# A change to a kernel

A Trainium2 kernel in raw Bass for eight cores. Each change is traced through the code before it is run; then its result is given, and at the end why.

## The inputs

From the reference program:

~~~python
kernel_name = 'mk_sandwich_d2_jaxref_1024_82a218'
~~~

The reference program's inputs, by name, type and shape, before any split over the cores:

~~~text
L0_attn_x: float32 [16, 2048, 1024]
L0_attn_ln1_w: float32 [1024]
L0_attn_ln1_b: float32 [1024]
L0_attn_ln2_w: float32 [1024]
L0_attn_ln2_b: float32 [1024]
L0_attn_time_decay: float32 [1024]
L0_attn_time_first: float32 [1024]
L0_attn_time_mix_k: float32 [1, 1, 1024]
L0_attn_time_mix_v: float32 [1, 1, 1024]
L0_attn_time_mix_r: float32 [1, 1, 1024]
L0_attn_w_key: float32 [1024, 1024]
L0_attn_w_value: float32 [1024, 1024]
L0_attn_w_recept: float32 [1024, 1024]
L0_attn_w_output: float32 [1024, 1024]
L0_attn_f_time_mix_k: float32 [1, 1, 1024]
L0_attn_f_time_mix_r: float32 [1, 1, 1024]
L0_attn_f_w_key: float32 [1024, 4096]
L0_attn_f_w_recept: float32 [1024, 1024]
L0_attn_f_w_value: float32 [4096, 1024]
L0_ffn_W_r: float32 [1024, 1024]
L0_ffn_W_k: float32 [1024, 1024]
L0_ffn_W_v: float32 [1024, 1024]
L0_ffn_mu_r: float32 [1024]
L0_ffn_mu_k: float32 [1024]
L1_attn_w_qkv: float32 [1024, 3072]
L1_attn_w_out: float32 [1024, 1024]
L1_ffn_W_r: float32 [1024, 1024]
L1_ffn_W_k: float32 [1024, 1024]
L1_ffn_W_v: float32 [1024, 1024]
L1_ffn_mu_r: float32 [1024]
L1_ffn_mu_k: float32 [1024]
~~~

## The kernel

This version passes the check below. Parts that the changes do not touch are left out, as marked.

~~~python
import contextlib
import numpy as np
import concourse.bass as bass
import concourse.mybir as mybir
F32 = mybir.dt.float32
BF16 = mybir.dt.bfloat16
AF = mybir.ActivationFunctionType
ALU = mybir.AluOpType
D = 1024
EPS = 1e-5
class Signal:
    def __init__(self, nc, stack, name):
        self.h = stack.enter_context(nc.semaphore(name))
        self.n = 0
        self.b = 0
    def up(self, by=1):
        self.n += by
        return self.h
class Tables:
    def __init__(self):
        self.now = None
    def use(self, a, name):
        if self.now != name:
            a.preload_act_table_set(name)
            self.now = name
class Signals:
    NAMES = (
        "ident",
        "w_ld0", "w_ld1", "w_ld2", "w_ld3", "w_cast", "prm",
        "x_ld0", "x_ld1", "c_ld0", "c_ld1", "r_ld",
        "st0", "st1", "st2", "st3",
        "bn", "var", "std", "lnr", "ybf", "tp", "yt", "aff",
# ... lines 33 to 39 stand in the diff
        self.every = [Signal(nc, stack, n) for n in self.NAMES]
        for n, s in zip(self.NAMES, self.every):
            self.__setattr__(n, s)
    def new_stage(self):
        for s in self.every:
            s.b = s.n
        return [(s.h, s.n) for s in self.every if s.n > 0]
def stage_entry(e, stand):
    for h, n in stand:
        e.wait_ge(h, n)
def ln_vector(v, S, xs, st, ag, ve, nb, k):
    nt = len(xs)
    for i, x in enumerate(xs):
        v.bn_stats(st[:, 12 * i:12 * i + 6], x[:, 0:512]).then_inc(S.bn.up(), 1)
        v.bn_stats(st[:, 12 * i + 6:12 * i + 12], x[:, 512:1024]).then_inc(S.bn.up(), 1)
    v.wait_ge(S.bn.h, S.bn.n)
    for i in range(nt):
        v.bn_aggr(ag[:, 2 * i:2 * i + 2], st[:, 12 * i:12 * i + 12]).then_inc(S.bn.up(), 1)
    v.wait_ge(S.bn.h, S.bn.n)
    v.tensor_scalar(ve, ag[:, 1:2 * nt:2], EPS, None, ALU.add).then_inc(S.var.up(), 1)
    v.wait_ge(S.std.h, S.std.b + k + 1)
    v.reciprocal(ve, ve).then_inc(S.bn.up(), 1)
    v.wait_ge(S.bn.h, S.bn.n)
    v.scalar_tensor_tensor(nb, ag[:, 0:2 * nt:2], -1.0, ve, ALU.mult, ALU.mult).then_inc(S.lnr.up(), 1)
def ln_root(a, S, ve, k):
    S.tables.use(a, "sqrt_and_others")
    a.wait_ge(S.var.h, S.var.b + k + 1)
    a.activation(ve, ve, AF.Sqrt).then_inc(S.std.up(), 1)
    a.wait_ge(S.lnr.h, S.lnr.b + k + 1)
def rows(ap):
    return ap.rearrange("(r p) c -> r p c", p=128)
def stats_rows(v, S, x, st, i):
    v.bn_stats(st[:, 12 * i:12 * i + 6], x[0]).then_inc(S.bn.up(), 1)
    v.bn_stats(st[:, 12 * i + 6:12 * i + 12], x[1]).then_inc(S.bn.up(), 1)
def stats_end(v, S, st, ag, nm, nt):
    v.wait_ge(S.bn.h, S.bn.n)
    for i in range(nt):
        v.bn_aggr(ag[:, 2 * i:2 * i + 2], st[:, 12 * i:12 * i + 12]).then_inc(S.bn.up(), 1)
    v.wait_ge(S.bn.h, S.bn.n)
    v.tensor_scalar(nm, ag[:, 0:2 * nt:2], -1.0, None, ALU.mult).then_inc(S.var.up(), 1)
def stats_vector(v, S, xs, st, ag, nm, k):
    nt = len(xs)
    if k >= 2:
        v.wait_ge(S.std.h, S.std.b + (2 + nt) * (k - 1))
    for i, x in enumerate(xs):
        stats_rows(v, S, x, st, i)
    stats_end(v, S, st, ag, nm, nt)
def stats_scalar(a, S, ag, nm, ve, nb, eps, nt, k):
# ... lines 88 to 91 left out
    a.activation(ve, ve, AF.Exp, scale=-0.5).then_inc(S.std.up(), 1)
# ... lines 93 to 96 left out
def halves(x):
    return (x[:, 0:512], x[:, 512:1024])
MEM0 = 16800
def stage_mixer(nc, block, S, ident, x_in, mT, w_key, w_value, w_recept, prm_d):
    stand = S.new_stage()
    mem = contextlib.ExitStack()
    CH = 256
    NCH = 8
    def sb(name, shape, dt):
        return mem.enter_context(nc.sbuf_tensor("A" + name, shape, dt))
    wts = [sb(n, [128, 8, 1024], BF16) for n in ("wk", "wv", "wr")]
    wk, wv, wr = wts
    prm = sb("prm", [128, 8, 8], F32)
    eu8 = sb("eu8", [128, 8], F32)
    dk8 = sb("dk8", [128, 8], F32)
    yT = sb("yT", [128, 8, 2049], BF16)
    ybf = sb("ybf", [128, 4, 1024], BF16)
    xt = sb("xt", [128, 2, 4, 1024], F32)
    st = sb("st", [128, 2, 48], F32)
    ag = sb("ag", [128, 2, 8], F32)
    ve = sb("ve", [128, 2, 4], F32)
    nb = sb("nb", [128, 2, 4], F32)
    diff = sb("diff", [128, CH], BF16)
    mix = sb("mix", [128, 2, 8, CH], BF16)
# ... lines 121 to 129 left out
    pT = [mem.enter_context(nc.psum_tensor(f"ApT{i}", [128, 8, 128], BF16)) for i in range(2)]
    pM = [mem.enter_context(nc.psum_tensor(f"ApM{i}", [128, 512], F32)) for i in range(4)]
    mem.close()
    x_rows = rows(x_in)
    m_rows = mT.rearrange("(a p) t -> a p t", p=128)
    xld = (S.x_ld0, S.x_ld1)
# ... lines 136 to 369 left out
def stage_wout(nc, block, S, x_in, mT, z_out, w_output):
    stand = S.new_stage()
    mem = contextlib.ExitStack()
    def sb(name, shape, dt):
        return mem.enter_context(nc.sbuf_tensor("F" + name, shape, dt))
    wo = sb("wo", [128, 8, 1024], BF16)
    mTc = sb("mTc", [128, 2, 8, 512], BF16)
    xt = sb("xt", [128, 2, 4, 1024], F32)
    zt = sb("zt", [128, 2, 4, 1024], F32)
    st = sb("st", [128, 2, 48], F32)
    ag = sb("ag", [128, 2, 8], F32)
    ve = sb("ve", [128, 2, 4], F32)
    nb = sb("nb", [128, 2, 4], F32)
    pA = [mem.enter_context(nc.psum_tensor(f"FpA{i}", [128, 512], F32)) for i in range(2)]
    mem.close()
    x_rows, z_rows = rows(x_in), rows(z_out)
    m_rows = mT.rearrange("(a p) t -> p a t", p=128)
    xld = (S.x_ld0, S.x_ld1)
    mld = (S.c_ld0, S.c_ld1)
    zst = (S.st0, S.st1)
    def sync(e):
        stage_entry(e, stand)
        def load(u):
# ... lines 393 to 400 left out
        for u in range(8):
            if u < 7:
                load(u + 1)
            for i in range(4):
                e.wait_ge(S.res.h, S.res.b + u * 8 + 2 * i + 2)
                e.dma_start(out=z_rows[u * 4 + i], in_=zt[:, u % 2, i, :]).then_inc(zst[u % 2].up(16), 16)
        e.wait_ge(zst[0].h, zst[0].n)
        e.wait_ge(zst[1].h, zst[1].n)
    def vector(v):
        stage_entry(v, stand)
        for u in range(8):
            pr = u % 2
            v.wait_ge(xld[pr].h, xld[pr].b + 64 * (u // 2 + 1))
            ln_vector(v, S, [xt[:, pr, i, :] for i in range(4)], st[:, pr], ag[:, pr], ve[:, pr], nb[:, pr], u)
            for g in range(8):
                mt, nh = g // 2, g % 2
                v.wait_ge(S.r_ps.h, S.r_ps.b + u * 8 + g + 1)
                v.wait_ge(S.ybf.h, S.ybf.b + u * 4 + mt + 1)
                zz = zt[:, pr, mt, nh * 512:nh * 512 + 512]
                v.tensor_add(zz, zz, pA[g % 2][:]).then_inc(S.res.up(), 1)
    def scalar(a):
        stage_entry(a, stand)
        for u in range(8):
# ... lines 424 to 427 left out
            for i in range(4):
                a.activation(zt[:, pr, i, :], xt[:, pr, i, :], AF.Identity, bias=nb[:, pr, i:i + 1],
                             scale=ve[:, pr, i:i + 1]).then_inc(S.ybf.up(), 1)
    def gpsimd(g):
        stage_entry(g, stand)
        for j in range(8):
            g.dma_start(out=wo[:, j, :], in_=w_output[j * 128:j * 128 + 128, :]).then_inc(S.p_ld0.up(16), 16)
    def tensor(t):
        stage_entry(t, stand)
        t.wait_ge(S.p_ld0.h, S.p_ld0.b + 8 * 16)
        for u in range(8):
            pr = u % 2
            t.wait_ge(mld[pr].h, mld[pr].b + 16 * (u // 2 + 1))
            for g in range(8):
                mt, nh = g // 2, g % 2
                if u * 8 + g >= 2:
                    t.wait_ge(S.res.h, S.res.b + u * 8 + g - 1)
                for dt in range(8):
                    ins = t.matmul(pA[g % 2][:], mTc[:, pr, dt, mt * 128:mt * 128 + 128],
                                   wo[:, dt, nh * 512:nh * 512 + 512], start=(dt == 0), stop=(dt == 7))
                ins.then_inc(S.r_ps.up(), 1)
    block.sync(sync)
    block.vector(vector)
# ... lines 451 to 719 stand in the diff
    block.scalar(scalar)
    block.gpsimd(gpsimd)
    block.tensor(tensor)
class CmixMem:
    def __init__(self, nc, P, w_at):
        def at(name, off, shape, dt):
            return nc.alloc_sbuf_tensor_at(P + name, shape, dt, offset=MEM0 + off)
        self.w = [at(n, off, [128, 8, 1024], BF16) for n, off in zip(("wr", "wk", "wv"), w_at)]
        self.mixk = at("mixk", 32768, [128, 2, 8, 512], BF16)
        self.mixr = at("mixr", 49152, [128, 8, 512], BF16)
        self.act = at("act", 57344, [128, 8, 512], BF16)
        self.sr = at("sr", 81920, [128, 4, 1024], F32)
        self.outf = at("outf", 98304, [128, 4, 1024], F32)
        self.xt = at("xt", 114688, [128, 4, 1024], F32)
        self.ybf = at("ybf", 180736, [128, 4, 1024], BF16)
        self.yT = at("yT", 188928, [128, 8, 513], BF16)
        self.diff = at("diff", 197152, [128, 2, 512], BF16)
        self.xr = at("xr", 199200, [128, 2, 1024], F32)
        self.st = at("st", 207392, [128, 2, 48], F32)
        self.ag = at("ag", 207776, [128, 2, 8], F32)
        self.nm = at("nm", 207840, [128, 2, 4], F32)
        self.ve = at("ve", 207872, [128, 2, 4], F32)
        self.nb = at("nb", 207904, [128, 2, 4], F32)
        self.mur = at("mur", 207936, [128, 8], F32)
        self.muk = at("muk", 207968, [128, 8], F32)
# ... lines 745 to 754 stand in the diff
    pT = [mem.enter_context(nc.psum_tensor(P + f"pT{i}", [128, 8, 128], BF16)) for i in range(2)]
    pG = [mem.enter_context(nc.psum_tensor(P + f"pG{i}", [128, 512], F32)) for i in range(3)]
    pK = [mem.enter_context(nc.psum_tensor(P + f"pK{i}", [128, 512], F32)) for i in range(3)]
    mem.close()
    wr, wk, wv = M.w
    x_rows, o_rows = rows(x_in), rows(x_out)
    xld = (S.c_ld0, S.c_ld1)
    NS = 8
    norms = ["in0", "in1"]
    for p in range(NS):
        if p + 2 < NS:
            norms.append(f"in{p + 2}")
        norms.append(f"out{p}")
    def sync(e):
        stage_entry(e, stand)
        e.dma_start(out=M.mur[:], in_=mu_d[0]).then_inc(S.prm.up(16), 16)
        e.dma_start(out=M.muk[:], in_=mu_d[1]).then_inc(S.prm.up(16), 16)
        def load(q):
            if q > 0:
                e.wait_ge(S.ybf.h, S.ybf.b + 4 * q)
            for i in range(4):
                e.dma_start(out=M.xt[:, i, :], in_=x_rows[q * 4 + i]).then_inc(S.x_ld0.up(16), 16)
        def again(q, i):
            r = q * 4 + i
            if r >= 2:
                e.wait_ge(S.res.h, S.res.b + r - 1)
            e.dma_start(out=M.xr[:, i % 2, :], in_=x_rows[r]).then_inc(xld[i % 2].up(16), 16)
        def store(q, i):
            e.wait_ge(S.res.h, S.res.b + q * 4 + i + 1)
            e.dma_start(out=o_rows[q * 4 + i], in_=M.outf[:, i, :]).then_inc(S.st0.up(16), 16)
# ... lines 785 to 798 left out
        e.wait_ge(S.st0.h, S.st0.n)
    def vector(v):
        stage_entry(v, stand)
        v.memset(M.zero[:], 0.0).then_inc(S.step.up(), 1)
        v.memset(M.eps[:], EPS).then_inc(S.step.up(), 1)
        def norm_in(q):
            k = norms.index(f"in{q}")
            v.wait_ge(S.x_ld0.h, S.x_ld0.b + 64 * (q + 1))
            stats_vector(v, S, [halves(M.xt[:, i, :]) for i in range(4)], M.st[:, k % 2], M.ag[:, k % 2],
                         M.nm[:, k % 2], k)
        def mixes(q, cb):
# ... lines 810 to 827 left out
        for cb in range(8):
            mixes(0, cb)
        for p in range(NS):
            if p + 2 < NS:
                norm_in(p + 2)
            for dt in range(8):
# ... lines 834 to 836 left out
                ru = M.relu[:, dt % 2, :]
# ... lines 838 to 842 left out
            for g in range(8):
                mt, nh = g // 2, g % 2
# ... lines 845 to 860 left out
        def root(name):
            k = norms.index(name)
            a.wait_ge(S.ybf.h, S.ybf.n)
            a.wait_ge(S.oln.h, S.oln.n)
            ve, nb = M.ve[:, k % 2], M.nb[:, k % 2]
            stats_scalar(a, S, M.ag[:, k % 2], M.nm[:, k % 2], ve, nb, M.eps, 4, k)
            return ve, nb
        def norm_in(q):
            ve, nb = root(f"in{q}")
            if q > 0:
                a.wait_ge(S.tp.h, S.tp.b + 8 * q)
            for i in range(4):
                a.activation(M.ybf[:, i, :], M.xt[:, i, :], AF.Identity, bias=nb[:, i:i + 1],
                             scale=ve[:, i:i + 1]).then_inc(S.ybf.up(), 1)
# ... lines 875 to 910 left out
        ve, nb = root(f"out{NS - 1}")
        for i in range(4):
            out(i, ve, nb)
    def gpsimd(g):
        stage_entry(g, stand)
        prefetch(g)
        for r in range(4 * NS):
            i = r % 4
            g.wait_ge(S.oln.h, S.oln.b + r + 1)
            g.wait_ge(xld[i % 2].h, xld[i % 2].b + 16 * (r // 2 + 1))
            g.tensor_add(M.outf[:, i, :], M.outf[:, i, :], M.xr[:, i % 2, :]).then_inc(S.res.up(), 1)
# ... lines 922 to 984 left out
        def at(name, off, shape, dt):
            return nc.alloc_sbuf_tensor_at("L" + name, shape, dt, offset=MEM0 + off)
# ... lines 987 to 990 left out
        self.xt = at("xt", 98816, [128, 2, 4, 1024], F32)
        self.wqkv = at("wqkv", 131584, [128, 8, 3072], BF16)
# ... lines 993 to 997 left out
        self.yT = at("yT", 180736, [128, 2, 8, 512], BF16)
        self.wout = at("wout", 180736, [128, 8, 1024], BF16)
        self.ybf = at("ybf", 197120, [128, 4, 1024], BF16)
        self.oL = at("oL", 197120, [128, 2, 1024], BF16)
        self.dsb = at("dsb", 201216, [128, 2, 512], F32)
        self.st = at("st", 205312, [128, 2, 48], F32)
        self.ag = at("ag", 205696, [128, 2, 8], F32)
        self.ve = at("ve", 205760, [128, 2, 4], F32)
        self.nb = at("nb", 205792, [128, 2, 4], F32)
        self.nm = at("nm", 205824, [128, 2, 4], F32)
        self.eps = at("eps", 205856, [128, 1], F32)
# ... lines 1009 to 1011 left out
def load_wqkv(g, S, M, wqkv_d):
    for part, sig in ((1024, S.p_ld0), (0, S.p_ld1), (2048, S.p_ld2)):
        for a in range(8):
            g.dma_start(out=M.wqkv[:, a, part:part + 1024],
                        in_=wqkv_d[a * 128:a * 128 + 128, part:part + 1024]).then_inc(sig.up(16), 16)
def stage_qkv(nc, block, S, ident, s, M, x_in):
    stand = S.new_stage()
    mem = contextlib.ExitStack()
    N = f"L{s}"
    pT = [mem.enter_context(nc.psum_tensor(N + f"pT{i}", [128, 8, 128], BF16)) for i in range(2)]
    pQ = [mem.enter_context(nc.psum_tensor(N + f"pQ{i}", [128, 512], F32)) for i in range(6)]
    mem.close()
    x_rows = x_in.rearrange("(s i g) d -> s g i d", s=2, g=4)
    xld = (S.x_ld0, S.x_ld1)
    wld = (S.p_ld0, S.p_ld1, S.p_ld2)
    xt, ybf, yT = M.xt, M.ybf, M.yT
    st, ag, nm, ve, nb = M.st, M.ag, M.nm, M.ve, M.nb
    def sync(e):
        stage_entry(e, stand)
        for g in range(4):
            if g >= 2:
                e.wait_ge(S.ybf.h, S.ybf.b + 4 * (g - 1))
            for i in range(4):
                e.dma_start(out=xt[:, g % 2, i, :],
                            in_=x_rows[s, g, i * 128:i * 128 + 128, :]).then_inc(xld[g % 2].up(16), 16)
# ... lines 1037 to 1070 left out
        def turned(g):
            for cb in range(8):
                a.wait_ge(S.tp.h, S.tp.b + g * 8 + cb + 1)
                a.copy(yT[:, g % 2, cb, :],
                       pT[cb % 2][:, 0:4, :].rearrange("p a q -> p (a q)")).then_inc(S.yt.up(), 1)
# ... lines 1076 to 1135 left out
def stage_attn(nc, block, S, ident, s, M, x_in, x_out, wout_d, prefetch):
    stand = S.new_stage()
    mem = contextlib.ExitStack()
    N = f"L{s}D"
    psc = [mem.enter_context(nc.psum_tensor(N + f"psc{i}", [128, 2, 512], F32)) for i in range(2)]
    poR = [mem.enter_context(nc.psum_tensor(N + f"poR{i}", [128, 512], F32)) for i in range(2)]
    poD = [mem.enter_context(nc.psum_tensor(N + f"poD{i}", [128, 512], F32)) for i in range(2)]
# ... lines 1143 to 1145 left out
    x_rows = x_in.rearrange("(s i g) d -> s g i d", s=2, g=4)
    o_rows = x_out.rearrange("(s i g) d -> s g i d", s=2, g=4)
# ... lines 1148 to 1151 left out
    xld = (S.x_ld0, S.x_ld1, S.c_ld0, S.c_ld1)
    ost = (S.o_st0, S.o_st1, S.o_st2, S.o_st3)
# ... lines 1154 to 1198 left out
        def turned(p):
            it, hp = pairs[p]
            for kind in range(2):
                v.wait_ge(S.ot.h, S.ot.b + 2 * p + kind + 1)
                to = M.odg[:, it % 2, kind, :, hp * 130:hp * 130 + 130].rearrange("p i (b c) -> p b i c", c=65)
                v.tensor_copy(to, poB[kind][:, 0:528].rearrange("p (b i c) -> p b i c", b=2, c=66)[:, :, :, 0:65]
                              ).then_inc(S.og.up(), 1)
# ... lines 1206 to 1215 left out
        for p, (it, hp) in enumerate(pairs):
# ... lines 1217 to 1242 left out
        for it in range(4):
# ... lines 1244 to 1267 left out
        for it in range(4):
# ... lines 1269 to 1286 left out
        for it in range(4):
# ... lines 1288 to 1297 left out
    def tensor(t):
# ... lines 1299 to 1330 left out
        def values(n):
# ... lines 1332 to 1334 left out
            po = poD if j < 4 else poR
# ... lines 1336 to 1349 left out
        def turn(p):
# ... lines 1351 to 1375 left out
        def turn4(it):
            for cb in range(8):
# ... lines 1378 to 1382 left out
                else:
                    t.wait_ge(S.yt.h, S.yt.b + q // 8 * 4 + q % 8 - 4 + 1)
                for ib in range(4):
                    t.wait_ge(S.o3.h, S.o3.b + (it * 4 + ib) * 2 + 2)
                    ins = t.transpose(poB[cb % 2][:, ib * 128:ib * 128 + 128],
                                      M.osum[:, it * 4 + ib, cb * 128:cb * 128 + 128], ident[:])
                ins.then_inc(S.tp.up(), 1)
        turn4(0)
        t.wait_ge(S.p_ld3.h, S.p_ld3.n)
        for it in range(4):
            t.wait_ge(S.aff.h, S.aff.b + it * 4 + 4)
            t.wait_ge(S.yt.h, S.yt.b + it * 4 + 4)
            for mt in range(4):
# ... lines 1396 to 1398 left out
                if r >= 3:
                    t.wait_ge(S.oln.h, S.oln.b + 2 * (r - 2))
# ... lines 1401 to 1404 left out
                ins.then_inc(S.r_ps.up(), 1)
# ... lines 1406 to 1411 left out
def _ap(nc, n, sh, dt=F32, kind="ExternalInput"):
    return nc.dram_tensor(n, sh, dt, kind=kind).ap()
def build_fused():
    nc = bass.Bass("TRN2", target_bir_lowering=False)
    x_in = _ap(nc, "x_in", [4096, 1024])
# ... lines 1417 to 1419 left out
    p1p = [_ap(nc, n, [128, 8]) for n in ("ln1w", "ln1b", "tmk", "tmv", "tmr", "td", "tf")]
    wo = _ap(nc, "wo", [1024, 1024])
    fwk = _ap(nc, "fwk", [1024, 4096])
    frc = _ap(nc, "frc", [1024, 1024])
    fwv = _ap(nc, "fwv", [4096, 1024])
    p2p = [_ap(nc, n, [128, 8]) for n in ("ln2w", "ln2b", "ftmk", "ftmr")]
    g_w = [_ap(nc, n, [1024, 1024]) for n in ("g_wrT", "g_wkT", "g_wvT")]
    g_mu = [_ap(nc, n, [128, 8]) for n in ("g_mur", "g_muk")]
    h_w = [_ap(nc, n, [1024, 1024]) for n in ("h_wrT", "h_wkT", "h_wvT")]
    h_mu = [_ap(nc, n, [128, 8]) for n in ("h_mur", "h_muk")]
    wqkv = _ap(nc, "wqkv", [1024, 3072])
    wout = _ap(nc, "wout", [1024, 1024])
# ... lines 1432 to 1438 stand in the diff
    x3 = _ap(nc, "x3", [4096, 1024], F32, kind="Internal")
    stack = contextlib.ExitStack()
    S = Signals(nc, stack)
    ident = stack.enter_context(nc.sbuf_tensor("ident", [128, 128], BF16))
    with nc.Block() as block:
        @block.gpsimd
        def _(g):
            g.memset(ident[:], 0.0).then_inc(S.ident.up(), 1)
            g.wait_ge(S.ident.h, 1)
            g.affine_select(out=ident[:], in_=ident[:], compare_op=ALU.not_equal, fill=1.0, base=0,
# ... lines 1449 to 1463 stand in the diff
                       (lambda g: load_cmix(g, S, H, h_w)) if s else (lambda g: load_wqkv(g, S, M, wqkv)))
        stage_cmix(nc, block, S, ident, "H", H, x3, out, h_w, h_mu, lambda g: None)
    stack.close()
    return nc
def _pack8(v):
    return np.ascontiguousarray(np.asarray(v, np.float32).reshape(8, 128).T)
def _cc(a):
    return np.ascontiguousarray(np.asarray(a, np.float32))
def kernel(**inp):
    NCORES = 8
    x = np.asarray(inp["L0_attn_x"], np.float32)
# ... lines 1475 to 1506 left out
    res = run_bass_kernel_spmd(
# ... lines 1508 to 1512 left out
~~~

## The check

Each version is built for the chip and then run in the instruction-level simulator with its race detector on. The run must end, and the outputs must be finite and agree with the reference within bounds. A version can fail by a data race, a semaphore race, a deadlock, NaN or inf, wrong values, a read of memory that it has not written, or a refusal by the build. The simulator fills memory that was never written with NaN and refuses most reads of bytes that still belong to an earlier tile.

## Change 1, to the kernel above

~~~diff
--- before.py
+++ after.py
@@ -33,7 +33,8 @@
         "dif", "mix", "k_ps", "k_ev", "v_ps", "v_ev", "r_ps", "r_ev",
         "rl", "act", "omul", "oln", "res", "step",
         "scan", "den", "rden", "mt",
-        "vt", "vaug", "vdil", "p_ld0", "p_ld1", "p_ld2", "p_ld3", "p_ld4", "p_ld5", "p_ld6", "p_ld7", "o_st0", "o_st1", "o_st2", "o_st3", "po_d", "sc", "pt", "po", "ob", "ot", "og", "scl", "ol", "o3",
+        "vt", "vaug", "vdil", "p_ld0", "p_ld1", "p_ld2", "p_ld3", "p_ld4", "p_ld5", "p_ld6", "p_ld7", "p_ld8", "p_ld9", "p_ld10", "p_ld11", "p_ld12", "p_ld13",
+        "z_ld0", "z_ld1", "a_ld0", "a_ld1", "o_st0", "o_st1", "o_st2", "o_st3", "po_d", "sc", "pt", "po", "ob", "ot", "og", "scl", "ol", "o3",
     )
     def __init__(self, nc, stack):
         self.tables = Tables()
@@ -451,269 +452,336 @@
     block.scalar(scalar)
     block.gpsimd(gpsimd)
     block.tensor(tensor)
-def stage_fkey(nc, block, S, ident, z_in, actT, srf, fwk_d, frc_d, prm_d):
+class FfnMem:
+    def __init__(self, nc):
+        def at(name, off, shape, dt):
+            return nc.alloc_sbuf_tensor_at("F" + name, shape, dt, offset=MEM0 + off)
+        self.fk = at("fk", 0, [128, 8, 4096], BF16)
+        self.fr = at("fr", 65536, [128, 8, 1024], BF16)
+        self.fv = at("fv", 81920, [128, 32, 1024], BF16)
+        self.actb = at("actb", 139264, [128, 3, 4, 512], BF16)
+        self.xt = at("xt", 151552, [128, 4, 1024], F32)
+        self.yT = at("yT", 167936, [128, 8, 513], BF16)
+        self.mixk = at("mixk", 176160, [128, 8, 512], BF16)
+        self.ybf = at("ybf", 184352, [128, 4, 1024], BF16)
+        self.diff = at("diff", 192544, [128, 2, 512], BF16)
+        self.mixr = at("mixr", 194592, [128, 8, 512], BF16)
+        self.srfb = at("srfb", 202784, [128, 2, 1024], BF16)
+        self.st = at("st", 206880, [128, 2, 48], F32)
+        self.ag = at("ag", 207264, [128, 2, 8], F32)
+        self.nm = at("nm", 207328, [128, 2, 4], F32)
+        self.ve = at("ve", 207360, [128, 2, 4], F32)
+        self.nb = at("nb", 207392, [128, 2, 4], F32)
+        self.prm = at("prm", 207424, [128, 4, 8], F32)
+        self.zero = at("zero", 207552, [128, 8], BF16)
+        self.eps = at("eps", 207584, [128, 1], F32)
+        self.relu = at("relu", 207616, [128, 2, 512], F32)
+        self.actc = at("actc", 0, [128, 2, 8, 2048], BF16)
+        self.zc = at("zc", 151552, [128, 2, 4, 1024], F32)
+        self.xr = at("xr", 184352, [128, 2, 1024], F32)
+        self.gate = at("gate", 192544, [128, 2, 512], F32)
+        self.srfc = at("srfc", 196640, [128, 4, 1024], BF16)
+def load_ffn(g, S, M, fk_d, fr_d, fv_d):
+    for c, sig in enumerate((S.p_ld7, S.p_ld8, S.p_ld9, S.p_ld10)):
+        for a in range(8):
+            g.dma_start(out=M.fk[:, a, c * 1024:c * 1024 + 1024],
+                        in_=fk_d[a * 128:a * 128 + 128, c * 1024:c * 1024 + 1024]).then_inc(sig.up(16), 16)
+    for a in range(8):
+        g.dma_start(out=M.fr[:, a, :], in_=fr_d[a * 128:a * 128 + 128, :]).then_inc(S.p_ld11.up(16), 16)
+    for a in range(28):
+        g.dma_start(out=M.fv[:, a, :], in_=fv_d[a * 128:a * 128 + 128, :]).then_inc(S.p_ld12.up(16), 16)
+def stage_ffn(nc, block, S, ident, M, x_in, z_in, x_out, act_d, srf_d, fk_d, fr_d, fv_d, prm_d, next_wv, next_rest):
     stand = S.new_stage()
     mem = contextlib.ExitStack()
-    def sb(name, shape, dt):
-        return mem.enter_context(nc.sbuf_tensor("F" + name, shape, dt))
-    fwk = sb("fwk", [128, 8, 4096], BF16)
-    frc = sb("frc", [128, 8, 1024], BF16)
-    prm = sb("prm", [128, 4, 8], F32)
-    yT = sb("yT", [128, 8, 2049], BF16)
-    ybf = sb("ybf", [128, 4, 1024], BF16)
-    xt = sb("xt2", [128, 2, 4, 1024], F32)
-    st = sb("st2", [128, 2, 48], F32)
-    ag = sb("ag2", [128, 2, 8], F32)
-    ve = sb("ve2", [128, 2, 4], F32)
-    nb = sb("nb2", [128, 2, 4], F32)
-    diff = sb("diff", [128, 512], BF16)
-    mix = sb("mix", [128, 8, 512], BF16)
-    actb = sb("actb", [128, 2, 512], BF16)
-    srfb = sb("srfb", [128, 4, 1024], BF16)
-    relu = sb("relu", [128, 512], F32)
     pT = [mem.enter_context(nc.psum_tensor(f"FpT{i}", [128, 8, 128], BF16)) for i in range(2)]
-    pB = [mem.enter_context(nc.psum_tensor(f"FpB{i}", [128, 512], F32)) for i in range(2)]
+    pK = [mem.enter_context(nc.psum_tensor(f"FpK{i}", [128, 512], F32)) for i in range(4)]
+    pR = [mem.enter_context(nc.psum_tensor(f"FpR{i}", [128, 512], F32)) for i in range(2)]
     mem.close()
-    z_rows, srf_rows = rows(z_in), rows(srf)
-    a_rows = actT.rearrange("(a p) t -> a p t", p=128)
-    xld = (S.x_ld0, S.x_ld1)
-    ast = (S.st0, S.st1)
-    def wblock(j):
-        if j < 32:
-            return fwk[:, j // 4, (j % 4) * 1024:(j % 4) * 1024 + 1024]
-        return frc[:, j - 32, :]
+    z_rows, x_rows, o_rows = rows(z_in), rows(x_in), rows(x_out)
+    s_rows = srf_d.rearrange("(u r p) c -> u p r c", r=4, p=128)
+    a_blk = act_d.rearrange("(u g p) t -> u g p t", g=8, p=128)
+    ast = (S.st0, S.st1, S.st2)
+    xld = (S.c_ld0, S.c_ld1)
+    zld = (S.z_ld0, S.z_ld1)
+    ald = (S.a_ld0, S.a_ld1)
+    ost = (S.o_st0, S.o_st1)
+    NS = 8
+    TURN = 24
+    def act_out(n):
+        return [(ast[s].h, ast[s].b + 16 * ((n - s + 2) // 3)) for s in range(3) if n > s]
     def sync(e):
         stage_entry(e, stand)
+        def load(q):
+            if q > 0:
+                e.wait_ge(S.ybf.h, S.ybf.b + 4 * q)
+            for i in range(4):
+                e.dma_start(out=M.xt[:, i, :], in_=z_rows[q * 4 + i]).then_inc(S.x_ld0.up(16), 16)
+        def put(n):
+            e.wait_ge(S.act.h, S.act.b + 4 * n + 4)
+            e.dma_start(out=a_blk[n // 8, n % 8], in_=M.actb[:, n % 3].rearrange("p a t -> p (a t)")
+                        ).then_inc(ast[n % 3].up(16), 16)
+        load(0)
         for j, p in enumerate(prm_d):
-            e.dma_start(out=prm[:, j, :], in_=p).then_inc(S.prm.up(16), 16)
-        for s in range(2):
-            for slab in range(4):
-                q = s * 4 + slab
-                if q >= 2:
-                    e.wait_ge(S.ybf.h, S.ybf.b + (q - 1) * 4)
-                for i in range(4):
-                    e.dma_start(out=xt[:, slab % 2, i, :],
-                                in_=z_rows[s * 16 + slab * 4 + i]).then_inc(xld[slab % 2].up(16), 16)
-            for ch in range(4):
-                c = s * 4 + ch
-                for ft in range(32):
-                    e.wait_ge(S.act.h, S.act.b + c * 32 + ft + 1)
-                    e.dma_start(out=a_rows[ft][:, c * 512:c * 512 + 512],
-                                in_=actb[:, ft % 2, :]).then_inc(ast[ft % 2].up(16), 16)
-                for i in range(4):
-                    e.wait_ge(S.r_ev.h, S.r_ev.b + c * 8 + 2 * i + 2)
-                    e.dma_start(out=srf_rows[c * 4 + i], in_=srfb[:, i, :]).then_inc(S.st2.up(16), 16)
-        e.wait_ge(ast[0].h, ast[0].n)
-        e.wait_ge(ast[1].h, ast[1].n)
-        e.wait_ge(S.st2.h, S.st2.n)
-    def vector(v):
-        stage_entry(v, stand)
-        v.wait_ge(S.prm.h, S.prm.b + 64)
-        def mixes(off, j):
-            for cb in range(8):
-                v.wait_ge(S.mix.h, S.mix.n)
-                v.tensor_sub(diff[:], yT[:, cb, 1 + off:513 + off], yT[:, cb, off:512 + off]).then_inc(S.dif.up(), 1)
-                v.wait_ge(S.dif.h, S.dif.n)
-                v.scalar_tensor_tensor(mix[:, cb, :], diff[:], prm[:, j, cb:cb + 1], yT[:, cb, off:512 + off],
-                                       ALU.mult, ALU.add).then_inc(S.mix.up(), 1)
-        for s in range(2):
-            v.wait_ge(S.mix.h, S.mix.n)
-            v.memset(yT[:, :, 0:1], 0.0).then_inc(S.dif.up(), 1)
-            for slab in range(4):
-                pr = slab % 2
-                q = s * 4 + slab
-                v.wait_ge(xld[pr].h, xld[pr].b + 64 * (q // 2 + 1))
-                ln_vector(v, S, [xt[:, pr, i, :] for i in range(4)], st[:, pr], ag[:, pr], ve[:, pr], nb[:, pr], q)
-            v.wait_ge(S.yt.h, S.yt.b + (s * 4 + 4) * 8)
-            for cb in range(8):
-                v.tensor_scalar(yT[:, cb, 1:2049], yT[:, cb, 1:2049], prm[:, 0, cb:cb + 1], prm[:, 1, cb:cb + 1],
-                                ALU.mult, ALU.add).then_inc(S.aff.up(), 1)
-            v.wait_ge(S.aff.h, S.aff.n)
-            v.wait_ge(S.dif.h, S.dif.n)
-            for ch in range(4):
-                c = s * 4 + ch
-                if c > 0:
-                    v.wait_ge(S.r_ps.h, S.r_ps.b + c * 8)
-                mixes(ch * 512, 2)
-                for ft in range(32):
-                    i = c * 32 + ft
-                    v.wait_ge(S.k_ps.h, S.k_ps.b + i + 1)
-                    v.wait_ge(S.act.h, S.act.n)
-                    v.tensor_scalar_max(relu[:], pB[ft % 2][:], 0.0).then_inc(S.rl.up(), 1)
-                    if i >= 2:
-                        v.wait_ge(ast[ft % 2].h, ast[ft % 2].b + 16 * (i // 2))
-                    v.wait_ge(S.rl.h, S.rl.n)
-                    v.tensor_mul(actb[:, ft % 2, :], relu[:], relu[:]).then_inc(S.act.up(), 1)
-                mixes(ch * 512, 3)
-    def scalar(a):
-        stage_entry(a, stand)
-        for s in range(2):
-            for slab in range(4):
-                pr = slab % 2
-                q = s * 4 + slab
-                ln_root(a, S, ve[:, pr], q)
-                if q > 0:
-                    a.wait_ge(S.tp.h, S.tp.b + q * 8)
-                for i in range(4):
-                    a.activation(ybf[:, i, :], xt[:, pr, i, :], AF.Identity, bias=nb[:, pr, i:i + 1],
-                                 scale=ve[:, pr, i:i + 1]).then_inc(S.ybf.up(), 1)
-                if slab == 0 and s > 0:
-                    a.wait_ge(S.mix.h, S.mix.b + s * 64)
-                for cb in range(8):
-                    a.wait_ge(S.tp.h, S.tp.b + q * 8 + cb + 1)
-                    a.copy(yT[:, cb, 1 + slab * 512:513 + slab * 512],
-                           pT[cb % 2][:, 0:4, :].rearrange("p a q -> p (a q)")).then_inc(S.yt.up(), 1)
-            for ch in range(4):
-                c = s * 4 + ch
-                if c > 0:
-                    a.wait_ge(S.st2.h, S.st2.b + 64 * c)
-                for g in range(8):
-                    mt, nh = g // 2, g % 2
-                    a.wait_ge(S.r_ps.h, S.r_ps.b + c * 8 + g + 1)
-                    S.tables.use(a, "sigmoid_and_others")
-                    a.activation(srfb[:, mt, nh * 512:nh * 512 + 512], pB[g % 2][:],
-                                 AF.Sigmoid).then_inc(S.r_ev.up(), 1)
-    def gpsimd(g):
-        stage_entry(g, stand)
-        for j in range(40):
-            src = (fwk_d[j // 4 * 128:j // 4 * 128 + 128, (j % 4) * 1024:(j % 4) * 1024 + 1024] if j < 32
-                   else frc_d[(j - 32) * 128:(j - 32) * 128 + 128, :])
-            g.dma_start(out=wblock(j), in_=src).then_inc(S.p_ld0.up(16), 16)
-    def tensor(t):
-        stage_entry(t, stand)
-        t.wait_ge(S.p_ld0.h, S.p_ld0.b + 40 * 16)
-        for s in range(2):
-            for slab in range(4):
-                q = s * 4 + slab
-                for cb in range(8):
-                    if q * 8 + cb >= 2:
-                        t.wait_ge(S.yt.h, S.yt.b + q * 8 + cb - 1)
-                    for i in range(4):
-                        if cb == 0:
-                            t.wait_ge(S.ybf.h, S.ybf.b + q * 4 + i + 1)
-                        ins = t.transpose(pT[cb % 2][:, i, :], ybf[:, i, cb * 128:cb * 128 + 128], ident[:])
-                    ins.then_inc(S.tp.up(), 1)
-            for ch in range(4):
-                c = s * 4 + ch
-                for ft in range(32):
-                    if ft >= 2:
-                        t.wait_ge(S.rl.h, S.rl.b + c * 32 + ft - 1)
-                    elif c > 0:
-                        t.wait_ge(S.r_ev.h, S.r_ev.b + c * 8 - 1 + ft)
-                    for ct in range(8):
-                        if ft == 0:
-                            t.wait_ge(S.mix.h, S.mix.b + c * 16 + ct + 1)
-                        ins = t.matmul(pB[ft % 2][:], fwk[:, ct, ft * 128:ft * 128 + 128], mix[:, ct, :],
-                                       start=(ct == 0), stop=(ct == 7))
-                    ins.then_inc(S.k_ps.up(), 1)
-                for g in range(8):
-                    mt, nh = g // 2, g % 2
-                    if g >= 2:
-                        t.wait_ge(S.r_ev.h, S.r_ev.b + c * 8 + g - 1)
-                    else:
-                        t.wait_ge(S.rl.h, S.rl.b + c * 32 + 31 + g)
-                    for ct in range(8):
-                        if g == 0:
-                            t.wait_ge(S.mix.h, S.mix.b + c * 16 + 8 + ct + 1)
-                        ins = t.matmul(pB[g % 2][:], mix[:, ct, mt * 128:mt * 128 + 128],
-                                       frc[:, ct, nh * 512:nh * 512 + 512], start=(ct == 0), stop=(ct == 7))
-                    ins.then_inc(S.r_ps.up(), 1)
-    block.sync(sync)
-    block.vector(vector)
-    block.scalar(scalar)
-    block.gpsimd(gpsimd)
-    block.tensor(tensor)
-def stage_fvalue(nc, block, S, x_in, z_in, actT, srf, x_out, fwv_d):
-    stand = S.new_stage()
-    mem = contextlib.ExitStack()
-    def sb(name, shape, dt):
-        return mem.enter_context(nc.sbuf_tensor("F" + name, shape, dt))
-    fwv = sb("fwv", [128, 32, 1024], BF16)
-    actc = sb("actc", [128, 2, 32, 512], BF16)
-    zc = sb("zc", [128, 2, 4, 1024], F32)
-    srfc = sb("srfc", [128, 2, 4, 1024], BF16)
-    xc = sb("xc", [128, 4, 1024], F32)
-    gate = sb("gate", [128, 512], F32)
-    st = sb("st3", [128, 2, 48], F32)
-    ag = sb("ag3", [128, 2, 8], F32)
-    ve = sb("ve3", [128, 2, 4], F32)
-    nb = sb("nb3", [128, 2, 4], F32)
-    pC = [mem.enter_context(nc.psum_tensor(f"FpC{i}", [128, 512], F32)) for i in range(2)]
-    mem.close()
-    x_rows, z_rows, srf_rows, o_rows = rows(x_in), rows(z_in), rows(srf), rows(x_out)
-    a_cols = actT.rearrange("(a p) t -> p a t", p=128)
-    ald = (S.c_ld0, S.c_ld1)
-    zld = (S.x_ld0, S.x_ld1)
-    ost = (S.st0, S.st1)
-    def sync(e):
-        stage_entry(e, stand)
-        def load(u):
-            pr = u % 2
-            if u >= 2:
-                e.wait_ge(S.v_ps.h, S.v_ps.b + (u - 1) * 8)
-                e.wait_ge(ost[pr].h, ost[pr].n)
-            e.dma_start(out=actc[:, pr], in_=a_cols[:, :, u * 512:u * 512 + 512]).then_inc(ald[pr].up(16), 16)
+            e.dma_start(out=M.prm[:, j, :], in_=p).then_inc(S.prm.up(16), 16)
+        load(1)
+        for q in range(NS):
+            for n in range(6):
+                put(q * 8 + n)
+            if q + 2 < NS:
+                load(q + 2)
+            put(q * 8 + 6)
+            put(q * 8 + 7)
             for i in range(4):
-                e.dma_start(out=zc[:, pr, i, :], in_=z_rows[u * 4 + i]).then_inc(zld[pr].up(16), 16)
-                e.dma_start(out=srfc[:, pr, i, :], in_=srf_rows[u * 4 + i]).then_inc(zld[pr].up(16), 16)
-        load(0)
-        for u in range(8):
-            if u < 7:
-                load(u + 1)
-            if u > 0:
-                e.wait_ge(S.res.h, S.res.b + u * 4)
+                e.wait_ge(S.r_ev.h, S.r_ev.b + q * 8 + 2 * i + 2)
+                e.dma_start(out=s_rows[q, :, i, :], in_=M.srfb[:, i % 2, :]).then_inc(S.st3.up(16), 16)
+        def acts(u):
+            if u < 2:
+                e.wait_ge(S.k_ps.h, S.k_ps.b + 256)
+            else:
+                e.wait_ge(S.v_ps.h, S.v_ps.b + 8 * (u - 1))
+            for h, n in act_out(8 * (u + 1)):
+                e.wait_ge(h, n)
+            e.dma_start(out=M.actc[:, u % 2], in_=a_blk[u].rearrange("g p t -> p g t")).then_inc(ald[u % 2].up(16), 16)
+        def zload(u):
+            if u == 0:
+                e.wait_ge(S.ybf.h, S.ybf.b + 4 * NS)
+            elif u == 1:
+                e.wait_ge(S.mix.h, S.mix.b + 16 * NS)
+                e.wait_ge(S.k_ps.h, S.k_ps.b + 256)
+            else:
+                e.wait_ge(ost[u % 2].h, ost[u % 2].n)
             for i in range(4):
-                e.dma_start(out=xc[:, i, :], in_=x_rows[u * 4 + i]).then_inc(S.r_ld.up(16), 16)
-            for i in range(4):
-                e.wait_ge(S.res.h, S.res.b + u * 4 + i + 1)
-                e.dma_start(out=o_rows[u * 4 + i], in_=zc[:, u % 2, i, :]).then_inc(ost[u % 2].up(16), 16)
+                e.dma_start(out=M.zc[:, u % 2, i, :], in_=z_rows[u * 4 + i]).then_inc(zld[u % 2].up(16), 16)
+        def gates(u):
+            if u == 0:
+                e.wait_ge(S.r_ps.h, S.r_ps.b + 8 * NS)
+                e.wait_ge(S.st3.h, S.st3.n)
+            else:
+                e.wait_ge(S.v_ev.h, S.v_ev.b + 8 * u)
+            e.dma_start(out=M.srfc[:], in_=s_rows[u]).then_inc(S.r_ld.up(16), 16)
+        def again(u, i):
+            r = u * 4 + i
+            if r >= 2:
+                e.wait_ge(S.res.h, S.res.b + r - 1)
+            e.dma_start(out=M.xr[:, i % 2, :], in_=x_rows[r]).then_inc(xld[i % 2].up(16), 16)
+        def store(u, i):
+            e.wait_ge(S.res.h, S.res.b + u * 4 + i + 1)
+            e.dma_start(out=o_rows[u * 4 + i], in_=M.zc[:, u % 2, i, :]).then_inc(ost[u % 2].up(16), 16)
+        zload(0)
+        acts(0)
+        gates(0)
+        zload(1)
+        acts(1)
+        for u in range(NS):
+            if u + 2 < NS:
+                acts(u + 2)
+            if u + 1 < NS:
+                gates(u + 1)
+            again(u, 0)
+            again(u, 1)
+            store(u, 0)
+            again(u, 2)
+            store(u, 1)
+            again(u, 3)
+            store(u, 2)
+            store(u, 3)
+            if u + 2 < NS:
+                zload(u + 2)
         e.wait_ge(ost[0].h, ost[0].n)
         e.wait_ge(ost[1].h, ost[1].n)
     def vector(v):
         stage_entry(v, stand)
-        for u in range(8):
+        v.memset(M.zero[:], 0.0).then_inc(S.step.up(), 1)
+        v.memset(M.eps[:], EPS).then_inc(S.step.up(), 1)
+        def norm_in(q):
+            v.wait_ge(S.x_ld0.h, S.x_ld0.b + 64 * (q + 1))
+            stats_vector(v, S, [halves(M.xt[:, i, :]) for i in range(4)], M.st[:, q % 2], M.ag[:, q % 2],
+                         M.nm[:, q % 2], q)
+        def mixes(to, j, q, cb):
+            v.wait_ge(S.yt.h, S.yt.b + 9 * q + cb + 2)
+            i = S.mix.n - S.mix.b
+            if i >= 2:
+                v.wait_ge(S.mix.h, S.mix.b + i - 1)
+            d = M.diff[:, i % 2, :]
+            v.tensor_sub(d, M.yT[:, cb, 1:513], M.yT[:, cb, 0:512]).then_inc(S.dif.up(), 1)
+            v.wait_ge(S.dif.h, S.dif.n)
+            v.scalar_tensor_tensor(to[:, cb, :], d, M.prm[:, j, cb:cb + 1], M.yT[:, cb, 0:512],
+                                   ALU.mult, ALU.add).then_inc(S.mix.up(), 1)
+        norm_in(0)
+        v.wait_ge(S.prm.h, S.prm.b + 64)
+        for cb in range(8):
+            mixes(M.mixk, 2, 0, cb)
+        for q in range(NS):
+            for ft in range(32):
+                n = q * 32 + ft
+                g = n // 4
+                v.wait_ge(S.rl.h, S.rl.b + n + 1)
+                if ft % 4 == 0 and g >= 3:
+                    v.wait_ge(ast[g % 3].h, ast[g % 3].b + 16 * (g // 3))
+                ru = M.relu[:, n % 2, :]
+                v.tensor_mul(M.actb[:, g % 3, ft % 4, :], ru, ru).then_inc(S.act.up(), 1)
+                if ft < 8:
+                    if ft == 0 and q > 0:
+                        v.wait_ge(S.r_ps.h, S.r_ps.b + 8 * q)
+                    mixes(M.mixr, 3, q, ft)
+                if ft == 9 and q + 1 < NS:
+                    norm_in(q + 1)
+            if q + 1 < NS:
+                v.wait_ge(S.k_ps.h, S.k_ps.b + 32 * (q + 1))
+                for cb in range(8):
+                    mixes(M.mixk, 2, q + 1, cb)
+        for u in range(NS):
             pr = u % 2
-            v.wait_ge(zld[pr].h, zld[pr].b + 128 * (u // 2 + 1))
+            k = NS + u
+            v.wait_ge(zld[pr].h, zld[pr].b + 64 * (u // 2 + 1))
+            v.wait_ge(S.r_ld.h, S.r_ld.b + 16 * (u + 1))
+            v.wait_ge(S.std.h, S.std.b + 6 * (k - 1))
             for g in range(8):
                 mt, nh = g // 2, g % 2
-                v.wait_ge(S.v_ps.h, S.v_ps.b + u * 8 + g + 1)
-                v.wait_ge(S.omul.h, S.omul.n)
-                v.tensor_mul(gate[:], srfc[:, pr, mt, nh * 512:nh * 512 + 512], pC[g % 2][:]).then_inc(S.v_ev.up(), 1)
+                n = u * 8 + g
+                v.wait_ge(S.v_ps.h, S.v_ps.b + n + 1)
+                if n >= 2:
+                    v.wait_ge(S.omul.h, S.omul.b + n - 1)
+                v.tensor_mul(M.gate[:, g % 2, :], M.srfc[:, mt, nh * 512:nh * 512 + 512],
+                             pK[n % 4][:]).then_inc(S.v_ev.up(), 1)
                 v.wait_ge(S.v_ev.h, S.v_ev.n)
-                zz = zc[:, pr, mt, nh * 512:nh * 512 + 512]
-                v.tensor_add(zz, zz, gate[:]).then_inc(S.omul.up(), 1)
-            v.wait_ge(S.omul.h, S.omul.n)
-            ln_vector(v, S, [zc[:, pr, i, :] for i in range(4)], st[:, pr], ag[:, pr], ve[:, pr], nb[:, pr], u)
-            v.wait_ge(S.r_ld.h, S.r_ld.b + 64 * (u + 1))
-            for i in range(4):
-                v.wait_ge(S.oln.h, S.oln.b + u * 4 + i + 1)
-                v.tensor_add(zc[:, pr, i, :], zc[:, pr, i, :], xc[:, i, :]).then_inc(S.res.up(), 1)
+                zz = M.zc[:, pr, mt, nh * 512:nh * 512 + 512]
+                v.tensor_add(zz, zz, M.gate[:, g % 2, :]).then_inc(S.omul.up(), 1)
+                if nh == 1:
+                    v.wait_ge(S.omul.h, S.omul.n)
+                    stats_rows(v, S, halves(M.zc[:, pr, mt, :]), M.st[:, k % 2], mt)
+            stats_end(v, S, M.st[:, k % 2], M.ag[:, k % 2], M.nm[:, k % 2], 4)
     def scalar(a):
         stage_entry(a, stand)
-        for u in range(8):
-            pr = u % 2
-            ln_root(a, S, ve[:, pr], u)
+        a.wait_ge(S.step.h, S.step.b + 2)
+        def root(k):
+            a.wait_ge(S.ybf.h, S.ybf.n)
+            a.wait_ge(S.oln.h, S.oln.n)
+            ve, nb = M.ve[:, k % 2], M.nb[:, k % 2]
+            stats_scalar(a, S, M.ag[:, k % 2], M.nm[:, k % 2], ve, nb, M.eps, 4, k)
+            return ve, nb
+        def norm_in(q, i, ve, nb):
+            a.activation(M.ybf[:, i, :], M.xt[:, i, :], AF.Identity, bias=nb[:, i:i + 1],
+                         scale=ve[:, i:i + 1]).then_inc(S.ybf.up(), 1)
+        def turned(q):
+            if q > 0:
+                a.wait_ge(S.mix.h, S.mix.b + 16 * q)
+            a.wait_ge(S.yt.h, S.yt.n)
+            a.copy(M.yT[:, :, 0:1], M.zero[:].unsqueeze(2) if q % 4 == 0 else M.yT[:, :, 512:513]).then_inc(S.yt.up(), 1)
+            a.wait_ge(S.yt.h, S.yt.n)
+            for cb in range(8):
+                a.wait_ge(S.tp.h, S.tp.b + q * 8 + cb + 1)
+                a.activation(M.yT[:, cb, 1:513], pT[cb % 2][:, 0:4, :].rearrange("p a q -> p (a q)"), AF.Identity,
+                             bias=M.prm[:, 1, cb:cb + 1], scale=M.prm[:, 0, cb:cb + 1]).then_inc(S.yt.up(), 1)
+        ve, nb = root(0)
+        for i in range(4):
+            norm_in(0, i, ve, nb)
+        a.wait_ge(S.prm.h, S.prm.b + 64)
+        turned(0)
+        for q in range(NS):
+            for ft in range(32):
+                n = q * 32 + ft
+                a.wait_ge(S.k_ps.h, S.k_ps.b + n + 1)
+                if n >= 2:
+                    a.wait_ge(S.act.h, S.act.b + n - 1)
+                a.activation(M.relu[:, n % 2, :], pK[n % 4][:], AF.Relu).then_inc(S.rl.up(), 1)
+                if q + 1 < NS:
+                    if ft == 15:
+                        ve, nb = root(q + 1)
+                        a.wait_ge(S.tp.h, S.tp.b + 8 * (q + 1))
+                    if 16 <= ft < 20:
+                        norm_in(q + 1, ft - 16, ve, nb)
+                    if ft == TURN:
+                        turned(q + 1)
+            S.tables.use(a, "sigmoid_and_others")
+            for g in range(8):
+                mt, nh = g // 2, g % 2
+                n = q * 8 + g
+                a.wait_ge(S.r_ps.h, S.r_ps.b + n + 1)
+                if nh == 0 and n >= 4:
+                    a.wait_ge(S.st3.h, S.st3.b + 16 * (n // 2 - 1))
+                a.activation(M.srfb[:, mt % 2, nh * 512:nh * 512 + 512], pR[n % 2][:], AF.Sigmoid).then_inc(S.r_ev.up(), 1)
+        for u in range(NS):
+            ve, nb = root(NS + u)
             for i in range(4):
-                a.activation(zc[:, pr, i, :], zc[:, pr, i, :], AF.Identity, bias=nb[:, pr, i:i + 1],
-                             scale=ve[:, pr, i:i + 1]).then_inc(S.oln.up(), 1)
+                a.activation(M.zc[:, u % 2, i, :], M.zc[:, u % 2, i, :], AF.Identity, bias=nb[:, i:i + 1],
+                             scale=ve[:, i:i + 1]).then_inc(S.oln.up(), 1)
     def gpsimd(g):
         stage_entry(g, stand)
-        for j in range(32):
-            g.dma_start(out=fwv[:, j, :], in_=fwv_d[j * 128:j * 128 + 128, :]).then_inc(S.p_ld0.up(16), 16)
+        load_ffn(g, S, M, fk_d, fr_d, fv_d)
+        for h, n in act_out(64):
+            g.wait_ge(h, n)
+        for a in range(28, 32):
+            g.dma_start(out=M.fv[:, a, :], in_=fv_d[a * 128:a * 128 + 128, :]).then_inc(S.p_ld13.up(16), 16)
+        g.wait_ge(S.r_ps.h, S.r_ps.b + 8 * NS)
+        next_wv(g)
+        for u in range(NS):
+            if u == 6:
+                g.wait_ge(S.v_ps.h, S.v_ps.b + 8 * 7)
+                next_rest(g)
+            for i in range(4):
+                r = u * 4 + i
+                g.wait_ge(S.oln.h, S.oln.b + r + 1)
+                g.wait_ge(xld[i % 2].h, xld[i % 2].b + 16 * (r // 2 + 1))
+                g.tensor_add(M.zc[:, u % 2, i, :], M.zc[:, u % 2, i, :], M.xr[:, i % 2, :]).then_inc(S.res.up(), 1)
     def tensor(t):
         stage_entry(t, stand)
-        for u in range(8):
+        wld = (S.p_ld7, S.p_ld8, S.p_ld9, S.p_ld10)
+        def turn(q):
+            for cb in range(8):
+                if q * 8 + cb >= 2:
+                    n = q * 8 + cb - 2
+                    t.wait_ge(S.yt.h, S.yt.b + 9 * (n // 8) + n % 8 + 2)
+                for i in range(4):
+                    if cb == 0:
+                        t.wait_ge(S.ybf.h, S.ybf.b + q * 4 + i + 1)
+                    ins = t.transpose(pT[cb % 2][:, i, :], M.ybf[:, i, cb * 128:cb * 128 + 128], ident[:])
+                ins.then_inc(S.tp.up(), 1)
+        turn(0)
+        for q in range(NS):
+            for ft in range(32):
+                n = q * 32 + ft
+                if q == 0 and ft % 8 == 0:
+                    t.wait_ge(wld[ft // 8].h, wld[ft // 8].n)
+                if n >= 4:
+                    t.wait_ge(S.rl.h, S.rl.b + n - 3)
+                for ct in range(8):
+                    if ft == 0:
+                        t.wait_ge(S.mix.h, S.mix.b + q * 16 + ct + 1)
+                    ins = t.matmul(pK[n % 4][:], M.fk[:, ct, ft * 128:ft * 128 + 128], M.mixk[:, ct, :],
+                                   start=(ct == 0), stop=(ct == 7))
+                ins.then_inc(S.k_ps.up(), 1)
+                if ft == TURN and q + 1 < NS:
+                    turn(q + 1)
+            if q == 0:
+                t.wait_ge(S.p_ld11.h, S.p_ld11.n)
+            for g in range(8):
+                mt, nh = g // 2, g % 2
+                n = q * 8 + g
+                if n >= 2:
+                    t.wait_ge(S.r_ev.h, S.r_ev.b + n - 1)
+                for ct in range(8):
+                    if g == 0:
+                        t.wait_ge(S.mix.h, S.mix.b + q * 16 + 8 + ct + 1)
+                    ins = t.matmul(pR[n % 2][:], M.mixr[:, ct, mt * 128:mt * 128 + 128],
+                                   M.fr[:, ct, nh * 512:nh * 512 + 512], start=(ct == 0), stop=(ct == 7))
+                ins.then_inc(S.r_ps.up(), 1)
+        t.wait_ge(S.rl.h, S.rl.b + 256)
+        t.wait_ge(S.p_ld12.h, S.p_ld12.n)
+        for u in range(NS):
             pr = u % 2
             t.wait_ge(ald[pr].h, ald[pr].b + 16 * (u // 2 + 1))
-            if u == 0:
-                t.wait_ge(S.p_ld0.h, S.p_ld0.b + 32 * 16)
             for g in range(8):
                 mt, nh = g // 2, g % 2
-                if u * 8 + g >= 2:
-                    t.wait_ge(S.v_ev.h, S.v_ev.b + u * 8 + g - 1)
+                n = u * 8 + g
+                if n >= 4:
+                    t.wait_ge(S.v_ev.h, S.v_ev.b + n - 3)
                 for ft in range(32):
-                    ins = t.matmul(pC[g % 2][:], actc[:, pr, ft, mt * 128:mt * 128 + 128],
-                                   fwv[:, ft, nh * 512:nh * 512 + 512], start=(ft == 0), stop=(ft == 31))
+                    if n == 0 and ft == 28:
+                        t.wait_ge(S.p_ld13.h, S.p_ld13.n)
+                    at = ft % 4 * 512 + mt * 128
+                    ins = t.matmul(pK[n % 4][:], M.actc[:, pr, ft // 4, at:at + 128],
+                                   M.fv[:, ft, nh * 512:nh * 512 + 512], start=(ft == 0), stop=(ft == 31))
                 ins.then_inc(S.v_ps.up(), 1)
     block.sync(sync)
     block.vector(vector)
@@ -745,10 +813,12 @@
         self.zero = at("zero", 208000, [128, 8], BF16)
         self.eps = at("eps", 208032, [128, 1], F32)
         self.relu = at("relu", 208064, [128, 2, 512], F32)
+def load_one(g, w, d, sig):
+    for a in range(8):
+        g.dma_start(out=w[:, a, :], in_=d[a * 128:a * 128 + 128, :]).then_inc(sig.up(16), 16)
 def load_cmix(g, S, M, w_d):
     for w, d, sig in zip(M.w, w_d, (S.p_ld4, S.p_ld5, S.p_ld6)):
-        for a in range(8):
-            g.dma_start(out=w[:, a, :], in_=d[a * 128:a * 128 + 128, :]).then_inc(sig.up(16), 16)
+        load_one(g, w, d, sig)
 def stage_cmix(nc, block, S, ident, P, M, x_in, x_out, w_d, mu_d, prefetch):
     stand = S.new_stage()
     mem = contextlib.ExitStack()
@@ -1432,7 +1502,7 @@
     out = _ap(nc, "out", [4096, 1024], F32, kind="ExternalOutput")
     mT = _ap(nc, "mT", [1024, 4096], BF16, kind="Internal")
     z_scr = _ap(nc, "z_scr", [4096, 1024], F32, kind="Internal")
-    actT = _ap(nc, "actT", [4096, 4096], BF16, kind="Internal")
+    actT = _ap(nc, "actT", [8192, 2048], BF16, kind="Internal")
     srf = _ap(nc, "srf", [4096, 1024], BF16, kind="Internal")
     x1 = _ap(nc, "x1", [4096, 1024], F32, kind="Internal")
     x2 = _ap(nc, "x2", [4096, 1024], F32, kind="Internal")
@@ -1449,15 +1519,14 @@
                             pattern=[[-1, 128]], channel_multiplier=1).then_inc(S.ident.up(), 1)
         stage_mixer(nc, block, S, ident, x_in, mT, wk, wv, wr, p1p)
         stage_wout(nc, block, S, x_in, mT, z_scr, wo)
-        stage_fkey(nc, block, S, ident, z_scr, actT, srf, fwk, frc, p2p)
-        stage_fvalue(nc, block, S, x_in, z_scr, actT, srf, x1, fwv)
+        F = FfnMem(nc)
         G = CmixMem(nc, "G", (0, 16384, 65536))
         H = CmixMem(nc, "H", (131584, 147968, 164352))
         M = AttnMem(nc)
-        def ahead_g(g):
-            load_cmix(g, S, G, g_w)
-            load_wqkv(g, S, M, wqkv)
-        stage_cmix(nc, block, S, ident, "G", G, x1, x2, g_w, g_mu, ahead_g)
+        stage_ffn(nc, block, S, ident, F, x_in, z_scr, x1, actT, srf, fwk, frc, fwv, p2p,
+                  lambda g: load_one(g, G.w[2], g_w[2], S.p_ld6),
+                  lambda g: (load_one(g, G.w[0], g_w[0], S.p_ld4), load_one(g, G.w[1], g_w[1], S.p_ld5)))
+        stage_cmix(nc, block, S, ident, "G", G, x1, x2, g_w, g_mu, lambda g: load_wqkv(g, S, M, wqkv))
         for s in range(2):
             stage_qkv(nc, block, S, ident, s, M, x2)
             stage_attn(nc, block, S, ident, s, M, x2, x3, wout,
~~~

### Trace

1. The hunks, in the diff's order.
   - `NAMES` gains `p_ld8`..`p_ld13`, `z_ld0/1` and `a_ld0/1`.
   - `stage_fkey` and `stage_fvalue` are replaced by `FfnMem`, `load_ffn` and `stage_ffn`. These touch fixed SBUF offsets, PSUM tiles `pT`x2, `pK`x4 and `pR`x2, store semaphores `st0`..`st3`, and 8 slabs of 512 tokens.
   - `load_one` is split out of `load_cmix`.
   - `actT` becomes [8192, 2048].
   - The build calls `stage_ffn` with two prefetch lambdas. G's weight load moves from the cmix prefetch into the FFN.

2. Space and overlays. `relu` ends at 207616+4096 = 211712, and with MEM0 16800 that is 228512, below 224 KiB = 229376. The first-phase list tiles without overlap except `actb` (139264..151552), which covers `fv` rows 28..31 (81920+28*2048 = 139264). Those rows are loaded only after `act_out(64)`. PSUM is 2+4+2 = 8 banks, one 2 KiB tile each. Both fit.

3. Does each second-phase overlay wait for its old readers?
   - `actc` (0..65536) lies on `fk`; `acts(0)` and `acts(1)` wait `k_ps` 256.
   - `zc` slot 0 is exactly `xt`; `zload(0)` waits `ybf` 32.
   - `zc` slot 1 (167936..184320) is `yT` and `mixk`; `zload(1)` waits `mix` 128 and `k_ps` 256.
   - `xr` is `ybf`. `again(0,0)` has no wait of its own, but sync has passed `k_ps` 256, and the last transposes precede that matmul. The Trainium skill's TensorE page says matmuls complete in program order.
   - `gate` covers `diff` and part of `mixr`; its write follows `v_ps`, after all `r_ps` matmuls.
   - `srfc` (196640..204832) covers the end of `mixr` and part of `srfb`; `gates(0)` waits `r_ps` 64 and all of `st3`.
   These close.

4. `actT` blocks: 8192 = 8*8*128 rows and 2048 = 4*512 columns, so block n holds ft groups 4n..4n+3 of slab n//8. The reader takes `ft // 4` and `ft % 4 * 512`, which matches. For n = 8, `act_out` gives counts 3, 3 and 2, which matches blocks 0,3,6 / 1,4,7 / 2,5. Each `ast` slot has one store in flight, because vector waits `16 * (g // 3)` before refilling it: g=3 waits 16, g=63 waits 21*16.

5. Counts on the turn. `yt` rises 9 per slab: one column copy and eight casts. For q=1, cb=0, tensor computes n=6 and waits 0+6+2 = 8, which is the evacuation of cb=6 in slab 0, the previous user of `pT[0]`. For q=7, cb=7, n=61 and the wait is 63+5+2 = 70: the last slab's copy and six casts, so cb=5 is out. `mixes` waits `9 * q + cb + 2`, the copy plus cast cb. `turned(q)` waits `mix` 16q, so all readers of the old `yT` are done. Closed.

6. Can the first phase lock? For q=0, vector posts `norm_in(1)` at ft 9, scalar takes the root at ft 15, and sync issues `load(2)` after `put(5)`, needing `ybf` 8 from ft 16..19. Tensor turns after ft 24 and scalar evacuates after its ft 24, which needs `k_ps` 25, already posted. Sigmoid needs `r_ps` and old `srfb` stores; sync reaches those stores after `put(7)`, at act 32. No cycle appears there.

7. `srfb` has two slots and one store semaphore. Is the reuse wait exact? Sync, for each i:
   `e.wait_ge(S.r_ev.h, S.r_ev.b + q * 8 + 2 * i + 2)`
   `e.dma_start(out=s_rows[q, :, i, :], in_=M.srfb[:, i % 2, :]).then_inc(S.st3.up(16), 16)`
   Scalar, before refilling a slot:
   `if nh == 0 and n >= 4: a.wait_ge(S.st3.h, S.st3.b + 16 * (n // 2 - 1))`
   At q=0, n=4 (row 2, slot 0), the wait is `st3 >= 16`, meant as "store 0 has finished reading slot 0".
   By then scalar has issued `r_ev` for rows 0 and 1, so sync may have issued store 0 at `r_ev` 2 and store 1 at `r_ev` 4. Nothing makes sync wait for store 0 before issuing store 1.

8. Both stores then increment `st3`, and the possible total is 32 while the wait asks for 16. The Trainium skill's DMA page says the increment of 16 is posted by up to 16 engines finishing independently, and that with two DMAs in flight on one semaphore a wait for the first one's count can be filled by early completions of the second. Completion is not FIFO per issuing engine. So `st3 >= 16` may be, for instance, 12 from store 0 and 4 from store 1, and scalar would overwrite slot 0 under an unfinished read.

9. Does another wait order them? Between the two stores sync has only an `r_ev` wait, which scalar meets without `st3` for rows 0 and 1. At row 3, n=6, the wait is 32 with stores 1 and 2 possibly in flight. At q=1, n=8, it is 48. At q=7, n=62, it is 16*30 with stores 29 and 30 possibly in flight. The removed stage kept four `srfb` rows and waited `64 * c`, the full total of everything issued so far, so its wait was exact. The new one is not. The other rotating streams here, `ast`, `xld`, `zld`, `ald` and `ost`, each have one semaphore per slot; `st3` is the exception.

10. Remaining places, second phase. `r_ld` has one `srfc` load in flight, since `gates(u)` waits `v_ev` 8u. `again` waits `res` r-1 and uses `xld[i % 2]`. `zload(u)` waits for all stores of its parity. `acts(2)` waits `v_ps` 8 and needs only the loads already issued, so no cycle. `pK` slots wait `v_ev` n-3, and the first four follow `rl` 256.

11. Prefetches. `G.w[2]` at 65536 lies on `fr` and follows `r_ps` 64. `G.w[0]` and `G.w[1]` occupy 0..32768, `actc` slot 0, whose last reader is u=6; the wait `v_ps` 56 covers it. gpsimd is held there before its u=6 adds, but the u=6 matmuls depend on no u=6 residual. `p_ld4`..`p_ld6` are still incremented before the cmix stage.

12. Operands. `tensor_mul` reads one PSUM input; ScalarE reads PSUM and writes SBUF; gpsimd touches only SBUF. The body of `stats_scalar` is only partly printed, but the vector waits of 6 per norm match `(2 + nt)` with nt=4. Nothing else fails.

13. The earliest fault is the first sigmoid refill in slab 0: a wait of 16 on `st3` that increments from store 0 or store 1 can meet. The unordered access to `srfb` is its consequence, so the semaphore race ranks first. It needs no special schedule for a detector, because no edge orders store 1's increment after the wait. The forecast is a semaphore race on `st3`; the main doubt is whether the detector takes one queue's stores as ordered.

Verdict before the run: it fails with a semaphore race (chance of passing: 14 in 100).

### Result

The version failed with a semaphore race.

~~~text
SemaphoreRace: Activation (I-14887) waits for semaphore $115 st3 >= 16, which can be met by SP (I-12360) (incremented it to 16) and also by SP (I-12362) (incremented it to 32): on hardware the wait may pass after either.
~~~

## Trying a fix

Steps 7 to 9 found it: Activation's wait `st3 >= 16` is the n=4 refill, and SP's two increments, to 16 and 32, are stores 0 and 1. Each `srfb` slot needs its own semaphore; `o_st2`, idle here, keeps the two-slot overlap that serial stores would lose.

~~~diff
--- before.py
+++ after.py
@@ -506,4 +506,5 @@
     ald = (S.a_ld0, S.a_ld1)
     ost = (S.o_st0, S.o_st1)
+    sst = (S.st3, S.o_st2)
     NS = 8
     TURN = 24
@@ -534,5 +535,5 @@
             for i in range(4):
                 e.wait_ge(S.r_ev.h, S.r_ev.b + q * 8 + 2 * i + 2)
-                e.dma_start(out=s_rows[q, :, i, :], in_=M.srfb[:, i % 2, :]).then_inc(S.st3.up(16), 16)
+                e.dma_start(out=s_rows[q, :, i, :], in_=M.srfb[:, i % 2, :]).then_inc(sst[i % 2].up(16), 16)
         def acts(u):
             if u < 2:
@@ -556,5 +557,6 @@
             if u == 0:
                 e.wait_ge(S.r_ps.h, S.r_ps.b + 8 * NS)
-                e.wait_ge(S.st3.h, S.st3.n)
+                e.wait_ge(sst[0].h, sst[0].n)
+                e.wait_ge(sst[1].h, sst[1].n)
             else:
                 e.wait_ge(S.v_ev.h, S.v_ev.b + 8 * u)
@@ -700,5 +702,5 @@
                 a.wait_ge(S.r_ps.h, S.r_ps.b + n + 1)
                 if nh == 0 and n >= 4:
-                    a.wait_ge(S.st3.h, S.st3.b + 16 * (n // 2 - 1))
+                    a.wait_ge(sst[mt % 2].h, sst[mt % 2].b + 16 * (n // 4))
                 a.activation(M.srfb[:, mt % 2, nh * 512:nh * 512 + 512], pR[n % 2][:], AF.Sigmoid).then_inc(S.r_ev.up(), 1)
         for u in range(NS):
~~~

Row r = n//2 refills slot r%2 after r//2 = n//4 earlier stores there: n=4 and n=6 wait 16, n=62 waits 240. The next store on a slot needs the `r_ev` posted after that wait, so its increment is ordered. `gates(0)` waits for both totals, 256 each. No new cycle or space arises. The remaining risk is a second fault that the race report hid in the large new stage or its overlays. Chance of passing: 84 in 100.

The patched version passed the check.

The pass confirms that one semaphore per `srfb` slot clears the race and that no second fault shows in the simulator; the patched version was not run on a chip. It cures the fault: each refill of a slot now waits for all earlier stores from that slot. The overlap of two stores and the rest of the change stay. No other printed place shows the same slip. The tries' counts of 16, 240 and 256 hold.

## Why change 1 failed

The deciding rule is on the DMA page of the Trainium skill: with two DMAs in flight on one semaphore, early engine completions of the second can fill the first's count.

Before the change, scalar waited `S.st2.b + 64 * c`, the total of all `srfb` stores issued up to then.

The result on a chip could be wrong: scalar may overwrite a slot that a store is still reading, so wrong sigmoid rows could reach `srf` (not run).

The trace in hindsight. The forecast was right, for the right cause. Steps 7 to 9 decided it, and they hold.

Recounted: n=4 gives 16, n=6 gives 32, n=8 gives 48, n=62 gives 480 = 16*30, and the removed stage waited 64c with four stores per slab. The sums 228512 and 139264 and the `yt` waits 8 and 70 hold. Step 4's "ft groups 4n..4n+3 of slab n//8" holds only with the groups counted over all slabs; within the slab they are 4(n%8)..4(n%8)+3.

The result settles step 13's doubt: the detector does not take the increments of these two stores of one queue on `st3` as ordered. Step 12 rested on the partly printed `stats_scalar`, inferring its six increments. The patched version keeps the code of steps 2 to 6 and 10 to 12, except that the `srfb` stores and the waits on them, `gates(0)` included, use `sst`; so no second fault shows there in the simulator.

To carry over. When a rewrite shrinks a buffer to rotating slots, check for every wait for "store k done" that each later increment of its semaphore is ordered after the wait, or after the increments that the wait counts. One semaphore per slot gives this when the next store from the slot follows the refill that waited. A wait for the full total issued gives it when later stores follow that wait.
